# A change to a kernel

A Trainium2 kernel in raw Bass. Each change is traced through the code before it is run; then its result is given, and at the end why.

## The inputs

The reference program's inputs, by name, type and shape:

~~~text
x: float32 [16, 64, 128]
ctx_1024: float32 [16, 64, 128]
_lenS2: int32 [16]
mask_BxSxS2_ik0: int32 [16, 64, 64]
L0_xattn_wq: float32 [128, 128]
L0_xattn_bq: float32 [128]
L0_xattn_wk: float32 [128, 128]
L0_xattn_bk: float32 [128]
L0_xattn_wv: float32 [128, 128]
L0_xattn_bv: float32 [128]
L0_xattn_wo: float32 [128, 128]
L0_xattn_bo: float32 [128]
L0_ffn_router_w: float32 [4, 128, 4]
L0_ffn_router_b: float32 [4, 4]
L0_ffn_ln_g: float32 [4, 4, 128]
L0_ffn_ln_b: float32 [4, 4, 128]
L0_ffn_w1: float32 [4, 4, 128, 512]
L0_ffn_b1: float32 [4, 4, 512]
L0_ffn_w2: float32 [4, 4, 512, 128]
L0_ffn_b2: float32 [4, 4, 128]
L1_xattn_Wq: float32 [128, 128]
L1_xattn_bq: float32 [128]
L1_xattn_Wk: float32 [128, 128]
L1_xattn_bk: float32 [128]
L1_xattn_Wv: float32 [128, 128]
L1_xattn_bv: float32 [128]
L1_xattn_Wo: float32 [128, 128]
L1_xattn_bo: float32 [128]
L1_ffn_gate_w: float32 [128, 8]
L1_ffn_gate_b: float32 [8]
L1_ffn_w1: float32 [8, 128, 512]
L1_ffn_b1: float32 [8, 512]
L1_ffn_w2: float32 [8, 512, 128]
L1_ffn_b2: float32 [8, 128]
L2_xattn_wq: float32 [16, 8, 8]
L2_xattn_bq: float32 [16, 8]
L2_xattn_wk: float32 [16, 8, 8]
L2_xattn_bk: float32 [16, 8]
L2_xattn_wv: float32 [16, 8, 8]
L2_xattn_bv: float32 [16, 8]
L2_xattn_wo: float32 [128, 128]
L2_xattn_bo: float32 [128]
L2_ffn_Wr: float32 [128, 8]
L2_ffn_br: float32 [8]
L2_ffn_W1: float32 [8, 128, 512]
L2_ffn_b1: float32 [8, 512]
L2_ffn_W2: float32 [8, 512, 128]
L2_ffn_b2: float32 [8, 128]
L3_xattn_wq: float32 [128, 128]
L3_xattn_wk: float32 [128, 128]
L3_xattn_wv: float32 [128, 128]
L3_xattn_wo: float32 [128, 128]
L3_xattn_bo: float32 [128]
L3_ffn_Wq: float32 [128, 128]
L3_ffn_Wk: float32 [128, 128]
L3_ffn_Wv: float32 [128, 128]
L3_ffn_Wo: float32 [128, 128]
L3_ffn_g1: float32 [128]
L3_ffn_b1: float32 [128]
L3_ffn_g2: float32 [128]
L3_ffn_b2: float32 [128]
L3_ffn_Wg: float32 [128, 8]
L3_ffn_W1: float32 [8, 128, 64]
L3_ffn_W2: float32 [8, 64, 128]
~~~

## The kernel

This version passes the check below. Parts that the changes do not touch are left out, as marked.

~~~python
from contextlib import ExitStack
import concourse.bass as bass
from concourse import mybir
F32 = mybir.dt.float32
I32 = mybir.dt.int32
ALU = mybir.AluOpType
ACT = mybir.ActivationFunctionType
AX = mybir.AxisListType.X
P = 128
BATCH, SEQ = 16, 64
TILES = BATCH * SEQ // P
HEADS, HD = 16, 8
# ... lines 13 to 17 left out
NEG_CACHE = -1e30 / SCALE
CAPACITY = int(1.25 * BATCH * SEQ / 8)
LAYERS0, E0, E8 = 4, 4, 8
CACHE, SELF = 3, 4
# ... lines 22 to 28 stand in the diff
    with ExitStack() as ctx:
        def sb(name, shape, dt=F32):
            return ctx.enter_context(nc.sbuf_tensor(name, shape, dt))
        def sem(name):
            return ctx.enter_context(nc.semaphore(name))
# ... lines 34 to 43 left out
        ctxT = sb("ctxT", [P, TILES * P])
        keys_all = sb("keys_all", [P, 2, TILES * SEQ])
        cacheV = sb("cacheV", [SEQ, BATCH, P])
        nat = sb("nat", [P, 12, P])
        wat = sb("wat", [P, 20, P])
# ... lines 49 to 55 stand in the diff
        b2_l12 = sb("b2_l12", [E8, 2, P])
        w1c = sb("w1c", [P, E8, FF // E8])
        w2c = sb("w2c", [P, CH, P])
        esel = sb("esel", [E8, E8, FF // E8])
        ident = sb("ident", [P, P])
        ones = sb("ones", [P, P])
# ... lines 62 to 78 left out
        mask = sb("mask", [P, TILES, SEQ], I32)
        kill = [sb(f"kill{i}", [P, SEQ], I32) for i in range(2)]
        xn = [sb(f"xn{i}", [P, P]) for i in range(2)]
        stat = [sb(f"stat{i}", [P, 6]) for i in range(2)]
        mv = [sb(f"mv{i}", [P, 2]) for i in range(2)]
# ... lines 84 to 93 stand in the diff
        probT = sb("probT", [P, HEADS, P])
        smax = sb("smax", [P, HEADS])
        rsum = sb("rsum", [P, HEADS])
        on = sb("on", [P, HEADS, HD])
# ... lines 98 to 110 left out
        seen = sb("seen", [P, TILES, E8])
        comb = sb("comb", [P, TILES, E8])
        combT = sb("combT", [E8, TILES * P])
        ps = ctx.enter_context(nc.psum_tensor("ps", [P, 8, 512], F32))
# ... lines 115 to 135 stand in the diff
        def kview(a, par):
            k = shape(a)[2]
            return kbd[par][:, 0:HEADS * k].rearrange("p (s j k) -> p s j k", s=2, k=k)
        def attention_tiles(a, eng, body):
# ... lines 140 to 150 left out
        def V(a, t):
            return TILES * a + t + 1
        def wait(eng, name, value):
            if not isinstance(value, int) or value > 0:
                eng.wait_ge(S[name], value)
        @block.sync
        def _(sp):
# ... lines 158 to 192 left out
            dst = out.rearrange("b s d -> (b s) d").rearrange("(t p) d -> p t d", p=P)
# ... lines 194 to 198 left out
        def _(pool):
            def ld(dst, src, s="in_bias"):
                pool.dma_start(dst, src).then_inc(S[s], 16)
# ... lines 202 to 209 left out
            pool.affine_select(out=ident[:], in_=ident[:], compare_op=ALU.not_equal, fill=1.0, base=0,
                               pattern=[[-1, P]], channel_multiplier=1).then_inc(S["c_id"], 1)
            pool.affine_select(out=m16[:], in_=m16[:], compare_op=ALU.is_ge, fill=0.0, base=0,
                               pattern=[[-HD, HEADS]], channel_multiplier=1).then_inc(S["c_id"], 1)
            pool.wait_ge(S["c_id"], 2)
            pool.affine_select(out=m16[:], in_=m16[:], compare_op=ALU.is_ge, fill=0.0, base=HD - 1,
                               pattern=[[HD, HEADS]], channel_multiplier=-1).then_inc(S["c_id"], 1)
            ld(bt_rows[0:64, 0, :], A["L0_ffn_b1"].rearrange("l e (c f) -> (l e c) f", f=P))
            ld(bt_rows[64:80, 0, :], A["L0_ffn_ln_g"].rearrange("l e h -> (l e) h"))
            ld(bt_rows[80:96, 0, :], A["L0_ffn_ln_b"].rearrange("l e h -> (l e) h"))
            ld(bt_rows[96:128, 0, :], A["L1_ffn_b1"].rearrange("e (c f) -> (e c) f", f=P))
            ld(bt_rows[0:32, 1, :], A["L2_ffn_b1"].rearrange("e (c f) -> (e c) f", f=P))
            for n, v in enumerate(("bq", "bk")):
                for a, w in enumerate((A[f"L0_xattn_{v}"], A[f"L1_xattn_{v}"], A[f"L2_xattn_{v}"].rearrange("h e -> (h e)"))):
# ... lines 224 to 239 stand in the diff
            ld(rw[:, 0:16].rearrange("p (l e) -> p l e", e=E0), A["L0_ffn_router_w"].rearrange("l h e -> h l e"))
            ld(rw[:, 16:24], A["L1_ffn_gate_w"])
            ld(rw[:, 24:32], A["L2_ffn_Wr"])
            ld(rw[:, 32:40], A["L3_ffn_Wg"])
            ld(b2_l0[:], A["L0_ffn_b2"].rearrange("l e h -> e l h"))
            ld(b2_l12[:, 0, :], A["L1_ffn_b2"])
            ld(b2_l12[:, 1, :], A["L2_ffn_b2"])
            pool.dma_start(cacheV[:], A["ctx_1024"].rearrange("b s d -> s b d")).then_inc(S["in_cv"], 16)
            pool.affine_select(out=tri[:], in_=ones[:], compare_op=ALU.is_ge, fill=0.0, base=0,
                               pattern=[[1, P]], channel_multiplier=-1).then_inc(S["c_pool"], 1)
            pool.affine_select(out=esel[:], in_=esel[:], compare_op=ALU.is_equal, fill=0.0, base=0,
                               pattern=[[-1, E8], [0, FF // E8]], channel_multiplier=1).then_inc(S["c_pool"], 1)
            pool.memset(epow[:, 0:TILES], -0.5).then_inc(S["c_pool"], 1)
            pool.memset(epow[:, TILES:2 * TILES], EPS).then_inc(S["c_pool"], 1)
            pool.memset(neg[:, 0:1], NEG_MASK).then_inc(S["c_pool"], 1)
            pool.memset(neg[:, 1:2], NEG_CACHE).then_inc(S["c_pool"], 1)
            pool.iota(order[:], pattern=[[-1, E8]], base=E8, channel_multiplier=0,
                      allow_small_or_imprecise_dtypes=True).then_inc(S["c_pool"], 1)
            pool.iota(iota_k[:], pattern=[[1, SEQ]], base=0, channel_multiplier=0,
                      allow_small_or_imprecise_dtypes=True).then_inc(S["c_pool"], 1)
# ... lines 260 to 273 stand in the diff
            def power(v, s, e, n, name, val):
                pool.wait_ge(S[name + "mv"], val)
                pool.tensor_tensor(e, v, epow[:, TILES:TILES + n], ALU.add).then_inc(S[name + "ve"], 1)
                pool.wait_ge(S[name + "ve"], val)
                pool.tensor_tensor(s, e, epow[:, 0:n], ALU.pow).then_inc(S[name + "rstd"], 1)
            def attention(a):
# ... lines 280 to 313 stand in the diff
            attention(0)
            norm(0)
            with pool.Fori(0, LAYERS0) as l:
                norm(l + 1)
                pool.tensor_copy(lay_gb[:], bt[:, LNG_L0:LNB_L0 + 16].rearrange("p (w l e) -> p w l e", w=2, e=E0)[:, :, bass.ds(l, 1), :]
# ... lines 319 to 321 left out
                for e in range(E0):
                    g = l * E0 + e
                    if e >= 2:
                        pool.wait_ge(S["e_h"], 8 * (g - 2) + 8)
# ... lines 326 to 333 left out
            pool.wait_ge(S["k_sb"], 8)
            for s in range(2):
                mult(keys_all[:, s], keys_all[:, s], past_k[:].rearrange("p t k -> p (t k)")).then_inc(S["c_cache"], 1)
            pool.wait_ge(S["in_cv"], 16)
            mult(cacheV[:], cacheV[:], past_v[0:SEQ, :, None].broadcast_to([SEQ, BATCH, P])).then_inc(S["c_cache"], 1)
            pool.wait_ge(S["c_cache"], 3)
# ... lines 340 to 343 left out
            pool.wait_ge(S["a_res"], TILES * 5)
            pool.tensor_tensor(x[:], x[:], cur[:], ALU.add).then_inc(S["l3_res"], 1)
        @block.scalar
        def _(act):
# ... lines 348 to 362 stand in the diff
                        wait(act, "a_s", V(a, f) - 2)
                        act.wait_ge(S["a_xT"], V(a, f))
                        turned = bankA[:, 0:P].rearrange("p (b k) -> p b k", b=2)
                        if a == SELF:
                            copy(xnT[par][:], turned[:, :, None, :].broadcast_to([P, 2, 2, SEQ])).then_inc(S["a_xT_sb"], 1)
                        else:
                            copy(xnT[par][:, :, 0, :], turned).then_inc(S["a_xT_sb"], 1)
                    if c is not None:
                        act.wait_ge(S["a_sub"], V(a, c))
                        pv = pview(a, par)
                        act.activation(pv, pv, ACT.Exp, scale=SCALE).then_inc(S["a_exp"], 1)
                    if f is not None:
                        if a >= CACHE:
                            wait(act, "a_kbd", V(a, f) - 2)
                        act.wait_ge(S["a_qk"], V(a, f))
                        q = bankA[:, 0:P].rearrange("p (s k) -> p s k", s=2)
                        for b in range(2):
                            r = slice(64 * b, 64 * b + 64)
                            if a < CACHE:
                                for s in range(2):
                                    last = act.activation(qT[par][r, s, r], q[r, s, :], ACT.Identity,
                                                          bias=bt[r, BQ + 2 * a + s:BQ + 2 * a + s + 1])
                            else:
                                copy(qT[par][r, :, r], q[r, :, :])
# ... lines 387 to 409 stand in the diff
                    act.wait_ge(S["n_T"], 2 * call + g + 1)
                    copy(dst[:, 512 * g:512 * g + 512], ps[:, 6 + g, :]).then_inc(S["n_T_sb"], 1)
            def gates(m, e):
                act.wait_ge(S["g_sub"], m + 1)
                act.activation(g_exp[:, :, 0:e], g_exp[:, :, 0:e], ACT.Exp).then_inc(S["g_ex"], 1)
            def gates_T(m, e):
                for g in range(2):
                    act.wait_ge(S["g_cT"], 2 * m + g + 1)
                    copy(combT[0:e, 512 * g:512 * g + 512], ps[0:e, 6 + g, :]).then_inc(S["g_cT_sb"], 1)
            def hidden(step, parity, col, func, first=False):
                if not first:
                    wait(act, "e_y", step - 1)
                for c in range(CH):
                    act.wait_ge(S["e_h"], 4 * step + c + 1)
                    act.activation(hs[parity][:, c, :], hid[c], func, bias=lay_b1[:, col + c:col + c + 1]).then_inc(S["e_h_sb"], 1)
            def biases(col, n, count, used=None):
                if used is not None:
                    act.wait_ge(S["e_h_sb"], used)
                    act.nop(nofuse=True)
# ... lines 429 to 434 stand in the diff
                biases(B1_L0 + 16 * l, 16, l + 1)
                gates(l, E0)
                for s in range(2 * E0):
                    hidden(8 * l + s, s % 2, s // 2 * CH, ACT.Gelu, first=(s < 2))
                    if s == 0:
# ... lines 440 to 445 stand in the diff
                biases(table, CH, laid, CH * base)
                hidden(base, 0, 0, ACT.Relu)
                gates_T(m, E8)
# ... lines 449 to 457 left out
            for s in range(2):
                for c in range(CH):
                    act.wait_ge(S["l3_h"], 4 * s + c + 1)
                    act.activation(hs[s][:, c, :], hid[c], ACT.Relu).then_inc(S["l3_h_sb"], 1)
                if s == 0:
                    gates_T(6, E8)
        @block.tensor
        def _(pe):
# ... lines 466 to 472 stand in the diff
                last = pe.transpose(ps[:, 5 + t // 4, (t % 4) * P:(t % 4 + 1) * P], ctx_tok[:, t, :], ident[:])
# ... lines 474 to 527 stand in the diff
                            ch = 4 * q + k
                            last = pe.transpose(ps[:, 4 + q % 2, k * P:(k + 1) * P], prob[par][:, ch * P:(ch + 1) * P], ident[:])
# ... lines 530 to 536 stand in the diff
                    chunks = 4 * GROUPS[a]
                    w = HEADS * (HD + 1) // chunks
                    v = vca[o] if a == CACHE else vbd[o]
# ... lines 540 to 543 left out
                    last.then_inc(S["a_o"], 1)
                def out_T(p):
                    pe.wait_ge(S["a_on"], V(a, p))
                    pe.transpose(bankB[:, 256:384], on[:].rearrange("p h d -> p (h d)"), ident[:]).then_inc(S["a_oT"], 1)
                def out_y(p):
# ... lines 549 to 576 stand in the diff
                for g in range(2):
                    for k in range(4):
                        last = pe.transpose(ps[:, 6 + g, k * P:(k + 1) * P], src[:, 4 * g + k, :], ident[:])
# ... lines 580 to 603 left out
            def hidden(step, half, slot, loads, src, first=False):
                if half == 0:
                    pe.wait_ge(S["in_w1" + "ab"[slot]], loads)
                for c in range(CH):
                    if not first:
                        wait(pe, "e_h_sb", 4 * step + c - 3)
                    pe.matmul(hid[c], lhsT=w1s[slot][:, c * P:(c + 1) * P], rhs=src[:, 512 * half:512 * half + 512],
                              start=True, stop=True).then_inc(S["e_h"], 1)
            def outputs(step, half, slot, loads, first=False):
                pe.wait_ge(S["e_h_sb"], 4 * step + 4)
                if half == 0:
                    pe.wait_ge(S["in_w2" + "ab"[slot]], loads)
                if not first:
                    wait(pe, "e_acc", step - 1)
                for k in range(4):
                    for c in range(CH):
                        last = pe.matmul(ps[:, 4 + half, k * P:(k + 1) * P], lhsT=hs[half][:, c, k * P:(k + 1) * P],
# ... lines 621 to 626 stand in the diff
                turn_tokens(2 * l + 1, xh)
                router(curT, bass.ds(l * E0, E0), E0)
                for s in range(2 * E0 + 1):
                    if s < 2 * E0:
                        e = s // 2
                        if s % 2 == 0:
                            pe.wait_ge(S["e_xe"], E0 * l + e + 1)
                        hidden(8 * l + s, s % 2, e % 2, 16 * (2 * l + e // 2 + 1), xe[e % 2], first=(s == 0))
                    if s == 0:
                        gates_T(l, E0)
                        gated_bias(b2_l0[:, bass.ds(l, 1), :].rearrange("e o h -> e (o h)"), E0)
                    else:
                        outputs(8 * l + s - 1, (s - 1) % 2, (s - 1) // 2 % 2, 16 * (2 * l + (s - 1) // 4 + 1), first=(s < 3))
                pe.wait_ge(S["g_init"], l + 1)
# ... lines 641 to 646 stand in the diff
                hidden(base, 0, 0, 16 * (base // 4 + 1), xhT)
                if m == 4:
                    rank()
# ... lines 650 to 676 left out
            for s in range(2):
# ... lines 678 to 689 left out
                last.then_inc(S["l3_y"], 1)
        @block.vector
        def _(dve):
            def link(ins, name, value):
                ins.then_inc(S[name], 1)
                dve.wait_ge(S[name], value)
            dve.wait_ge(S["c_id"], 3)
            dve.tensor_reduce(m8[:], m16[:].rearrange("p (i j) -> p j i", j=HEADS // 2), AX, ALU.add).then_inc(S["c_dve"], 1)
            dve.wait_ge(S["in_wt"], 16 * 20)
            for n in range(3):
                dve.tensor_tensor(nat[:, 4 + n, :].rearrange("p (h d) -> p h d", d=HD),
# ... lines 701 to 707 stand in the diff
                r = slice(64 * b, 64 * b + 64)
                dve.tensor_copy(len_half[r, :], len_f[r, :].rearrange("p (t b) -> p b t", b=2)[:, b]).then_inc(S["c_past"], 1)
            dve.wait_ge(S["c_past"], 2)
            dve.tensor_tensor(past_k[:], iota_k[:, None, :].broadcast_to([P, TILES, SEQ]),
                              len_half[:, :, None].broadcast_to([P, TILES, SEQ]), ALU.is_lt).then_inc(S["c_past"], 1)
            dve.tensor_tensor(past_v[:], iota_p[:, 0:1].broadcast_to([P, BATCH]), len_f[:], ALU.is_lt).then_inc(S["c_past"], 1)
            dve.tensor_scalar(kill_cache[:], iota_k[:], len_max[:, 0:1], None, ALU.is_ge).then_inc(S["c_past"], 1)
            dve.wait_ge(S["in_x"], 16)
            dve.wait_ge(S["in_mask"], 16)
            def attention(a):
                src = cur if a == SELF else x
                def stats(t, par):
                    link(dve.bn_stats(stat[par][:], src[:, bass.ds(t, 1), :].rearrange("p o d -> p (o d)")), "a_stat", V(a, t))
                    dve.nop(nofuse=True)
                    dve.bn_aggr(mv[par][:], stat[par][:]).then_inc(S["a_mv"], 1)
                def normal(t, par):
                    dve.wait_ge(S["a_mv"], V(a, t))
                    dve.wait_ge(S["a_rstd"], V(a, t))
                    wait(dve, "a_xT", V(a, t) - 2)
                    o = dve.tensor_scalar(xn[par][:], src[:, bass.ds(t, 1), :].rearrange("p o d -> p (o d)"),
# ... lines 728 to 739 stand in the diff
                                               0, None, ALU.is_equal), "a_kill", c + 1)
                        dve.nop(nofuse=True)
                        link(dve.copy_predicated(s, kill[par][:, None, None, :].broadcast_to(full),
                                                 neg[:, 0:1, None, None].broadcast_to(full)), "a_masked", c + 1)
# ... lines 744 to 749 left out
                    if a > 0 or not isinstance(c, int) or c >= 1:
                        dve.wait_ge(S["a_pT"], GROUP_BASE[a] + (GROUPS[a] * (c - 1) + 1 if not isinstance(c, int) or c >= 1 else 0))
                    dve.tensor_tensor(pview(a, par), s, mx[:, :, :, None].broadcast_to([P, n, j, k]), ALU.subtract
                                      ).then_inc(S["a_sub"], 1)
                def out_norm(p):
                    dve.wait_ge(S["a_o"], V(a, p))
                    o = bankB[:, 0:HEADS * (HD + 1)].rearrange("p (h w) -> p h w", w=HD + 1)
# ... lines 757 to 780 stand in the diff
                        dve.wait_ge(S["a_bo"], V(a, p))
# ... lines 782 to 801 stand in the diff
                for t in range(TILES):
                    last = dve.bn_stats(stat8[:, t, :], src[:, t, :])
                link(last, "n_stat", k + 1)
                dve.nop(nofuse=True)
# ... lines 806 to 812 left out
            def gate(m, e, bias, ranked=False):
                full = [P, TILES, e]
# ... lines 815 to 882 left out
            link(dve.tensor_tensor(x[:], x[:], cur[:], ALU.add), "l0_x", 1)
            for a, m, base in ((1, 4, STEP_L1), (2, 5, STEP_L2)):
# ... lines 885 to 896 left out
                dve.wait_ge(S["e_acc"], base + 2 * E8)
            attention(CACHE)
            norm(7, x, cur).then_inc(S["n_done"], 1)
# ... lines 900 to 908 stand in the diff
            for s in range(2):
                for c in range(CH):
                    k = 4 * s + c
                    dve.wait_ge(S["l3_h_sb"], k + 1)
                    dve.wait_ge(S["l3_gate"], k + 1)
                    dve.tensor_tensor(hs[s][:, c, :], ps[:, 4 + k % 2, :], hs[s][:, c, :], ALU.mult).then_inc(S["l3_gated"], 1)
                dve.wait_ge(S["l3_res"], 1)
                dve.wait_ge(S["l3_y"], s + 1)
                dve.tensor_tensor(x[:, 4 * s:4 * s + 4, :], ps[:, 6 + s, :].rearrange("p (t d) -> p t d", d=P),
                                  x[:, 4 * s:4 * s + 4, :], ALU.add).then_inc(S["l3_x"], 1)
BIAS_LOADS = 5 + 12 + 1 + 3 + 4 + 4 + 3 + 4 + 3
GATE_LINKS = 17
def kernel(**inputs):
# ... lines 922 to 931 left out
    shape = tuple(inputs["x"].shape)
# ... lines 933 to 936 left out
~~~

## The check

Each version is built for the chip and then run in the instruction-level simulator with its race detector on. The run must end, and the outputs must be finite and agree with the reference within bounds. A version can fail by a data race, a semaphore race, a deadlock, NaN or inf, wrong values, a read of memory that it has not written, or a refusal by the build. The simulator fills memory that was never written with NaN and refuses most reads of bytes that still belong to an earlier tile.

## Change 1, to the kernel above

~~~diff
--- before.py
+++ after.py
@@ -22,7 +22,7 @@
 GROUPS = [2, 2, 2, 4, 2]
 GROUP_BASE = [TILES * sum(GROUPS[:a]) for a in range(5)]
 B1_L0, LNG_L0, LNB_L0, B1_L1 = 0, 64, 80, 96
-B1_L2, BQ, BK = 128, 160, 166
+B1_L2, BQ, BK, BV = 128, 160, 166, 172
 STEP_L1 = 2 * LAYERS0 * E0
 STEP_L2 = STEP_L1 + 2 * E8
 def build(nc, A, out):
@@ -49,7 +49,10 @@
         rows8 = sb("rows8", [P, 3, HD])
         bt_rows = sb("bt_rows", [P, 2, P])
         bt = sb("bt", [P, 256])
-        bcast = sb("bcast", [P, 11, P])
+        bcast = sb("bcast", [P, 4, P])
+        bo = sb("bo", [1, 4, P])
+        out_bias = sb("out_bias", [P, 4, P])
+        bv_wide = sb("bv_wide", [P, 3, P])
         rbias = sb("rbias", [P, 4 * E0 + 2 * E8])
         rw = sb("rw", [P, 4 * E0 + 3 * E8])
         b2_l0 = sb("b2_l0", [E0, LAYERS0, P])
@@ -84,10 +87,10 @@
         ve = [sb(f"ve{i}", [P, 1]) for i in range(2)]
         rstd = [sb(f"rstd{i}", [P, 1]) for i in range(2)]
         xnT = [sb(f"xnT{i}", [P, 2, 2, SEQ]) for i in range(2)]
-        kvT = [sb(f"kvT{i}", [P, 2, 2, SEQ]) for i in range(2)]
         qT = [sb(f"qT{i}", [P, 2, P]) for i in range(2)]
         kT = [sb(f"kT{i}", [P, 2, SEQ]) for i in range(2)]
         kbd = [sb(f"kbd{i}", [P, HEADS * P]) for i in range(2)]
+        values_all = sb("values_all", [P, BATCH, HEADS // 2, 2 * (HD + 1)])
         vbd = [sb(f"vbd{i}", [P, 2, HEADS // 2, 2 * (HD + 1)]) for i in range(2)]
         vca = [sb(f"vca{i}", [P, 2, HEADS, HD + 1]) for i in range(2)]
         prob = [sb(f"prob{i}", [P, HEADS * P]) for i in range(2)]
@@ -115,21 +118,21 @@
         hid = [ps[:, c, :] for c in range(4)]
         bankA, bankB = ps[:, 6, :], ps[:, 7, :]
         names = """in_x in_ctx in_wt in_bias in_w2nd in_mask in_w1a in_w1b in_w2a in_w2b
-            c_id0 c_id c_pool c_dve c_bd c_past c_cache c_wT c_w_sb c_bT c_b_sb c_cT c_c_sb
+            c_id0 c_id c_pool c_dve c_bd c_past c_cache c_wT c_w_sb c_bvw c_bT c_b_sb c_cT c_c_sb
             a_stat a_mv a_ve a_rstd a_xn a_xT a_xT_sb a_qk a_qk_sb a_kv a_kbd a_vpast a_v a_s a_kill a_masked a_max a_sub a_exp
             a_pT a_pT_sb a_o a_rs a_on a_oT a_oT_sb a_y a_res a_aff
             n_stat n_mv n_ve n_rstd n_aff n_done n_T n_T_sb g_logits g_ln g_sub g_ex g_comb g_rank g_cT g_cT_sb g_b2 g_init
-            k_ps k_sb a_bo e_xe e_h e_h_sb e_y e_acc l0_x l3_res l3_gate l3_gated l3_h l3_h_sb l3_y l3_x stored""".split()
+            k_ps k_sb v_ps v_sb a_vb ob_ps ob_sb a_vm a_bo e_xe e_h e_h_sb e_y e_acc l0_x l3_res l3_gate l3_gated l3_h l3_h_sb l3_y l3_x stored""".split()
         names += ["in_cv", 'g_csum', 'lay_pool', 'lay_act']
         S = {n: sem(n) for n in names}
         block = ctx.enter_context(nc.Block())
         def shape(a):
             return (4, 4, P) if a == CACHE else (2, 8, SEQ)
-        def sview(a):
+        def sview(a, par):
             n, j, k = shape(a)
-            return ps[:, 0:n, :].rearrange("p i (j k) -> p i j k", k=k)
-        def vps(a):
-            return bankA[:, 2 * P:4 * P] if a == CACHE else ps[:, 2, 0:2 * P]
+            b0 = 0 if a == CACHE else 2 * par
+            return ps[:, b0:b0 + n, :].rearrange("p i (j k) -> p i j k", k=k)
+        tile_values = bankA[:, 2 * P:4 * P]
         def pview(a, par):
             n, j, k = shape(a)
             return prob[par][:, 0:HEADS * k].rearrange("p (i j k) -> p i j k", i=n, k=k)
@@ -224,16 +227,15 @@
                     row0 = 32 + 6 * n + 2 * a
                     for half in range(2):
                         ld(bt_rows[row0:row0 + 2, 1, 64 * half:64 * half + 64], w.rearrange("(s d) -> s d", s=2))
+            for a, w in enumerate((A["L0_xattn_bv"], A["L1_xattn_bv"], A["L2_xattn_bv"].rearrange("h e -> (h e)"))):
+                ld(bt_rows[44 + a:45 + a, 1, :], w.rearrange("(a n) -> a n", a=1))
             def every(v):
                 return v.partition_broadcast(P)
             ld(len_i[:], every(A["_lenS2"]))
-            ld(bcast[:, 0, :], every(A["L0_xattn_bv"]))
-            ld(bcast[:, 1, :], every(A["L1_xattn_bv"]))
-            ld(bcast[:, 2, :], every(A["L2_xattn_bv"].rearrange("h e -> (h e)")))
             for n, v in enumerate(("g1", "b1", "g2", "b2")):
-                ld(bcast[:, 3 + n, :], every(A[f"L3_ffn_{v}"]))
+                ld(bcast[:, n, :], every(A[f"L3_ffn_{v}"]))
             for l in range(4):
-                ld(bcast[:, 7 + l, :], every(A[f"L{l}_xattn_bo"]))
+                ld(bo[:, l, :], A[f"L{l}_xattn_bo"].rearrange("(a n) -> a n", a=1))
             ld(rbias[:, 0:16], every(A["L0_ffn_router_b"].rearrange("l e -> (l e)")))
             ld(rbias[:, 16:24], every(A["L1_ffn_gate_b"]))
             ld(rbias[:, 24:32], every(A["L2_ffn_br"]))
@@ -260,14 +262,14 @@
             pool.iota(iota_p[:], pattern=[[0, 1]], base=0, channel_multiplier=1,
                       allow_small_or_imprecise_dtypes=True).then_inc(S["c_pool"], 1)
             for i in range(2):
-                pool.memset(vbd[i][:], 0.0).then_inc(S["c_pool"], 1)
                 pool.memset(vca[i][:], 1.0).then_inc(S["c_pool"], 1)
-            pool.wait_ge(S["c_pool"], 13)
-            for i in range(2):
-                pool.memset(vbd[i][0:SEQ, :, :, HD:HD + 1], 1.0).then_inc(S["c_pool"], 1)
-                pool.memset(vbd[i][SEQ:P, :, :, 2 * HD + 1:2 * HD + 2], 1.0).then_inc(S["c_pool"], 1)
-            pool.wait_ge(S["c_pool"], 17)
-            pool.wait_ge(S["c_c_sb"], 2)
+            pool.memset(values_all[:], 0.0).then_inc(S["c_pool"], 1)
+            pool.wait_ge(S["c_pool"], 12)
+            pool.memset(values_all[0:SEQ, :, :, HD:HD + 1], 1.0).then_inc(S["c_pool"], 1)
+            pool.memset(values_all[SEQ:P, :, :, 2 * HD + 1:2 * HD + 2], 1.0).then_inc(S["c_pool"], 1)
+            pool.wait_ge(S["c_pool"], 14)
+            pool.wait_ge(S["c_b_sb"], 1)
+            pool.tensor_copy(bv_wide[:], bt[:, BV:BV + 3, None].broadcast_to([P, 3, P])).then_inc(S["c_bvw"], 1)
             pool.wait_ge(S["c_dve"], 1)
             def mult(o, a, b):
                 return pool.tensor_tensor(o, a, b, ALU.mult)
@@ -280,34 +282,38 @@
                 def body(f, s, c, p, nn, par):
                     if f is not None:
                         wait(pool, "a_s", V(a, f) - 2)
-                        if a < CACHE:
-                            tile = ctxT[:, bass.ds(f * P, P)].rearrange("p (b k) -> p b k", b=2)
-                            pool.tensor_copy(kvT[par][:], tile[:, :, None, :].broadcast_to([P, 2, 2, SEQ])).then_inc(S["a_kv"], 1)
                         kv, full = kview(a, par), [P, 2, HEADS // 2, SEQ]
                         hm = m8[:, None, :, None].broadcast_to(full)
                         if a <= CACHE:
                             old = keys_all[:, :, bass.ds(f * SEQ, SEQ)]
                             last = mult(kv[:, :, :, 0:SEQ], old[:, :, None, :].broadcast_to(full), hm)
-                        if a >= CACHE:
-                            pool.wait_ge(S["a_qk_sb"], V(a, f))
-                            k0 = SEQ if a == CACHE else 0
-                            last = mult(kv[:, :, :, k0:k0 + SEQ], kT[par][:, :, None, :].broadcast_to(full), hm)
-                        last.then_inc(S["a_kbd"], 1)
+                        if a < CACHE:
+                            last.then_inc(S["a_kbd"], 1)
                         if a != SELF:
                             pool.wait_ge(S["a_xn"], V(a, f))
                             tile = x[:, bass.ds(f, 1), :]
-                            pool.tensor_tensor(tile, tile, bcast[:, 7 + a:8 + a, :], ALU.add).then_inc(S["a_bo"], 1)
+                            pool.tensor_tensor(tile, tile, out_bias[:, a:a + 1, :], ALU.add).then_inc(S["a_bo"], 1)
+                    if nn is not None:
+                        o = 1 - par
+                        power(mv[o][:, 1:2], rstd[o][:], ve[o][:], 1, "a_", V(a, nn))
+                    if f is not None and a >= CACHE:
+                        pool.wait_ge(S["a_qk_sb"], V(a, f))
+                        k0 = SEQ if a == CACHE else 0
+                        mult(kv[:, :, :, k0:k0 + SEQ], kT[par][:, :, None, :].broadcast_to(full), hm).then_inc(S["a_kbd"], 1)
+                    if c is not None and a < CACHE:
+                        wait(pool, "a_o", V(a, c) - 2)
+                        pool.nop(nofuse=True)
+                        pool.tensor_copy(vbd[par][:], values_all[:, bass.ds(c * 2, 2), :, :]).then_inc(S["a_vb"], 1)
                     if c is not None and a == CACHE:
                         wait(pool, "a_o", V(a, c) - 2)
                         pool.nop(nofuse=True)
                         pool.tensor_copy(vca[par][0:SEQ, :, :, 0:HD],
                                          cacheV[:, bass.ds(c * 2, 2), :].rearrange("k b (h d) -> k b h d", d=HD)
                                          ).then_inc(S["a_vpast"], 1)
-                    if nn is not None:
-                        o = 1 - par
-                        power(mv[o][:, 1:2], rstd[o][:], ve[o][:], 1, "a_", V(a, nn))
                 if a < CACHE:
                     pool.wait_ge(S["k_sb"], 2 * (a + 1))
+                if a < SELF:
+                    pool.wait_ge(S["ob_sb"], a + 1)
                 attention_tiles(a, pool, body)
             def norm(k):
                 power(mv8[:, :, 1], rstd8[:], ve8[:], TILES, "n_", k + 1)
@@ -348,15 +354,37 @@
             def copy(o, i):
                 return act.activation(o, i, ACT.Copy)
             act.wait_ge(S["c_bT"], 1)
-            copy(bt[:], ps[:, 4, 0:256]).then_inc(S["c_b_sb"], 1)
+            copy(bt[:], bankB[:, 0:256]).then_inc(S["c_b_sb"], 1)
             act.wait_ge(S["c_b_sb"], 1)
             for g in range(2):
                 act.wait_ge(S["c_cT"], g + 1)
                 copy(ctxT[:, 512 * g:512 * g + 512], ps[:, 5 + g, :]).then_inc(S["c_c_sb"], 1)
-            for g in range(3):
+            def weights(g):
                 act.wait_ge(S["c_wT"], g + 1)
-                dst = wat[:, [0, 8, 12][g]:[0, 8, 12][g] + 4, :]
-                copy(dst, ps[:, g, :].rearrange("p (m n) -> p m n", n=P)).then_inc(S["c_w_sb"], 1)
+                slot = [0, 8, 12][g]
+                copy(wat[:, slot:slot + 4, :], (bankB if g else ps[:, 0, :]).rearrange("p (m n) -> p m n", n=P)
+                     ).then_inc(S["c_w_sb"], 1)
+            def context(a):
+                act.wait_ge(S["k_ps"], a + 1)
+                for s in range(2):
+                    if a == CACHE:
+                        copy(keys_all[:, s], ps[:, 4 + s, :]).then_inc(S["k_sb"], 1)
+                    else:
+                        act.activation(keys_all[:, s], ps[:, 4 + s, :], ACT.Identity,
+                                       bias=bt[:, BK + 2 * a + s:BK + 2 * a + s + 1]).then_inc(S["k_sb"], 1)
+                if a < CACHE:
+                    for g in range(4):
+                        act.wait_ge(S["v_ps"], 4 * a + g + 1)
+                        for half in range(2):
+                            r = slice(64 * half, 64 * half + 64)
+                            v = ps[r, g, :].rearrange("p (b c g d) -> p b c g d", b=4, g=2, d=HD)[:, :, :, half, :]
+                            last = copy(values_all[r, 4 * g:4 * g + 4, :, (HD + 1) * half:(HD + 1) * half + HD], v)
+                        last.then_inc(S["v_sb"], 1)
+                act.wait_ge(S["ob_ps"], a + 1)
+                copy(out_bias[:, a, :], bankA[:, 0:P]).then_inc(S["ob_sb"], 1)
+            weights(0)
+            act.wait_ge(S["c_pool"], 14)
+            context(0)
             def attention(a):
                 def body(f, s, c, p, nn, par):
                     if f is not None:
@@ -387,23 +415,33 @@
                         if a >= CACHE:
                             last = copy(kT[par][:], bankA[:, P:2 * P].rearrange("p (s k) -> p s k", s=2))
                         last.then_inc(S["a_qk_sb"], 1)
+                    if s is not None and a >= CACHE:
+                        act.wait_ge(S["a_vm"], TILES * (a - CACHE) + s + 1)
+                        wait(act, "a_o", V(a, s) - 2)
+                        o = 1 - par
+                        if a == CACHE:
+                            last = copy(vca[o][SEQ:P, :, :, 0:HD],
+                                        tile_values[SEQ:P, :].rearrange("p (b h d) -> p b h d", b=2, d=HD))
+                        else:
+                            for half in range(2):
+                                r = slice(64 * half, 64 * half + 64)
+                                last = copy(vbd[o][r, :, :, (HD + 1) * half:(HD + 1) * half + HD],
+                                            tile_values[r, :].rearrange("p (b c g d) -> p b c g d", b=2, g=2, d=HD)
+                                            [:, :, :, half, :])
+                        last.then_inc(S["a_v"], 1)
+                    def turned_probs(q):
+                        act.wait_ge(S["a_pT"], GROUP_BASE[a] + GROUPS[a] * c + q + 1)
+                        copy(probT[:, 4 * q:4 * q + 4, :], ps[:, 4 + q % 2, :].rearrange("p (c n) -> p c n", n=P)
+                             ).then_inc(S["a_pT_sb"], 1)
+                    if c is not None:
+                        wait(act, "a_o", V(a, c) - 1)
+                        turned_probs(0)
                     if p is not None:
                         act.wait_ge(S["a_oT"], V(a, p))
                         copy(oT[:], bankB[:, 256:384]).then_inc(S["a_oT_sb"], 1)
                     if c is not None:
-                        wait(act, "a_o", V(a, c) - 1)
-                        for q in range(GROUPS[a]):
-                            act.wait_ge(S["a_pT"], GROUP_BASE[a] + GROUPS[a] * c + q + 1)
-                            copy(probT[:, 4 * q:4 * q + 4, :], ps[:, 4 + q % 2, :].rearrange("p (c n) -> p c n", n=P)
-                                 ).then_inc(S["a_pT_sb"], 1)
-                if a <= CACHE:
-                    act.wait_ge(S["k_ps"], a + 1)
-                    for s in range(2):
-                        if a == CACHE:
-                            copy(keys_all[:, s], ps[:, s, :]).then_inc(S["k_sb"], 1)
-                        else:
-                            act.activation(keys_all[:, s], ps[:, s, :], ACT.Identity,
-                                           bias=bt[:, BK + 2 * a + s:BK + 2 * a + s + 1]).then_inc(S["k_sb"], 1)
+                        for q in range(1, GROUPS[a]):
+                            turned_probs(q)
                 attention_tiles(a, act, body)
             def transposed(call, dst):
                 for g in range(2):
@@ -429,6 +467,8 @@
                 act.activation(lay_b1[:, 0:n], bt[:, bass.ds(col, n)], ACT.Copy).then_inc(S["lay_act"], 1)
                 act.wait_ge(S["lay_act"], count)
             attention(0)
+            context(1)
+            weights(1)
             with act.Fori(0, LAYERS0) as l:
                 transposed(2 * l, curT)
                 transposed(2 * l + 1, xhT)
@@ -440,6 +480,9 @@
                         gates_T(l, E0)
             for a, m, base, table in ((1, 4, STEP_L1, B1_L1), (2, 5, STEP_L2, B1_L2)):
                 attention(a)
+                context(a + 1)
+                if a == 1:
+                    weights(2)
                 transposed(m + 4, xhT)
                 gates(m, E8)
                 laid = LAYERS0 + E8 * (m - 4) + 1
@@ -466,7 +509,7 @@
             pe.wait_ge(S["c_id"], 3)
             pe.wait_ge(S["in_bias"], 16 * BIAS_LOADS)
             for n in range(2):
-                last = pe.transpose(ps[:, 4, n * P:(n + 1) * P], bt_rows[:, n, :], ident[:])
+                last = pe.transpose(bankB[:, n * P:(n + 1) * P], bt_rows[:, n, :], ident[:])
             last.then_inc(S["c_bT"], 1)
             pe.wait_ge(S["in_ctx"], 16)
             for t in range(TILES):
@@ -474,54 +517,83 @@
                 if t % 4 == 3:
                     last.then_inc(S["c_cT"], 1)
             pe.wait_ge(S["in_wt"], 16 * 20)
-            pe.wait_ge(S["c_bd"], 3)
-            for m in range(12):
-                last = pe.transpose(ps[:, m // 4, (m % 4) * P:(m % 4 + 1) * P], nat[:, m, :], ident[:])
-                if m % 4 == 3:
-                    last.then_inc(S["c_wT"], 1)
-            pe.wait_ge(S["c_w_sb"], 3)
+            def weights(g):
+                if g == 1:
+                    pe.wait_ge(S["c_bd"], 3)
+                for m in range(4):
+                    last = pe.transpose((bankB if g else ps[:, 0, :])[:, m * P:(m + 1) * P], nat[:, 4 * g + m, :], ident[:])
+                last.then_inc(S["c_wT"], 1)
+            def context(a):
+                wk, wv, wo = (wat[:, 4 * a + n, :] for n in (1, 2, 3))
+                seqs = ctxT[:].rearrange("p (t b k) -> p b t k", b=2, k=SEQ)
+                for s in range(2):
+                    for b in range(2):
+                        last = pe.matmul(ps[64 * b:64 * b + 64, 4 + s, :].rearrange("p (t k) -> p t k", k=SEQ),
+                                         lhsT=(ident if a == CACHE else wk)[:, 64 * s:64 * s + 64], rhs=seqs[:, b],
+                                         start=True, stop=True)
+                last.then_inc(S["k_ps"], 1)
+                if a < CACHE:
+                    for b in range(BATCH):
+                        for half in range(2):
+                            last = pe.matmul(ps[64 * half:64 * half + 64, b // 4, (b % 4) * P:(b % 4 + 1) * P],
+                                             lhsT=ctxT[:, SEQ * b:SEQ * b + SEQ], rhs=wv, start=True, stop=True)
+                        if b % 4 == 3:
+                            last.then_inc(S["v_ps"], 1)
+                    if a == 0:
+                        pe.wait_ge(S["c_bvw"], 1)
+                    pe.matmul(bankA[:, 0:P], lhsT=bv_wide[:, a, :], rhs=wo, start=True, stop=False)
+                pe.matmul(bankA[:, 0:P], lhsT=ones[0:1, :], rhs=bo[:, a, :], start=(a == CACHE), stop=True
+                          ).then_inc(S["ob_ps"], 1)
+            def context_read(a):
+                pe.wait_ge(S["k_sb"], 2 * a + 2)
+                if a < CACHE:
+                    pe.wait_ge(S["v_sb"], 4 * a + 4)
+                pe.wait_ge(S["ob_sb"], a + 1)
+            weights(0)
+            pe.wait_ge(S["c_w_sb"], 1)
             pe.wait_ge(S["c_c_sb"], 2)
             pe.wait_ge(S["c_b_sb"], 1)
+            context(0)
+            context_read(0)
             def attention(a):
                 wq, wk, wv, wo = (wat[:, 4 * a + n, :] for n in range(4))
                 def front_x(f, par):
                     pe.wait_ge(S["a_xn"], V(a, f))
                     wait(pe, "a_qk_sb", V(a, f) - 1)
-                    if a == CACHE:
-                        wait(pe, "a_v", V(a, f) - 2)
+                    if a >= CACHE:
+                        wait(pe, "a_v", TILES * (a - CACHE) + f - 1)
                     pe.transpose(bankA[:, 0:P], xn[par][:], ident[:]).then_inc(S["a_xT"], 1)
                 def front_qk(f, par):
-                    pe.wait_ge(S["a_xT_sb"], V(a, f))
                     for n, w in enumerate((wq, wk) if a >= CACHE else (wq,)):
                         for s in range(2):
                             for b in range(2):
                                 last = pe.matmul(bankA[64 * b:64 * b + 64, n * P + 64 * s:n * P + 64 * s + 64],
                                                  lhsT=w[:, 64 * s:64 * s + 64], rhs=xnT[par][:, b, 0, :], start=True, stop=True)
                     last.then_inc(S["a_qk"], 1)
-                def score(s, o, f):
+                def new_values(s, o):
+                    for b in range(2):
+                        dst = tile_values[:, b * P:(b + 1) * P]
+                        if a == CACHE:
+                            last = pe.matmul(dst[SEQ:P, :], lhsT=xnT[o][:, b, 0, :], rhs=wv, start=True, stop=True)
+                        else:
+                            last = pe.matmul(dst, lhsT=xnT[o][:, b, :, :].rearrange("p d k -> p (d k)"), rhs=wv,
+                                             start=True, stop=True)
+                    last.then_inc(S["a_vm"], 1)
+                def score(s, o):
                     pe.wait_ge(S["a_kbd"], V(a, s))
-                    wait(pe, "a_sub", V(a, s) - 1)
-                    wait(pe, "a_v", V(a, s) - 1)
-                    if a == CACHE and f is not None:
-                        pe.wait_ge(S["a_qk_sb"], V(a, f))
-                    if a < CACHE:
-                        pe.wait_ge(S["a_kv"], V(a, s))
-                    src = kvT[o] if a < CACHE else xnT[o]
-                    for b in range(2):
-                        if a == CACHE:
-                            pe.matmul(vps(a)[SEQ:P, b * P:(b + 1) * P], lhsT=src[:, b, 0, :], rhs=wv, start=True, stop=True)
-                        else:
-                            pe.matmul(vps(a)[:, b * P:(b + 1) * P], lhsT=src[:, b, :, :].rearrange("p d k -> p (d k)"),
-                                      rhs=wv, start=True, stop=True)
+                    pe.wait_ge(S["a_qk_sb"], V(a, s))
+                    if a == CACHE:
+                        wait(pe, "a_sub", V(a, s) - 1)
+                    else:
+                        wait(pe, "a_sub", V(a, s) - 2)
                     kv, (n, j, k) = kview(a, o), shape(a)
                     for i in range(n):
                         half, h0 = i * j // 8, i * j % 8
-                        last = pe.matmul(sview(a)[:, i, :, :], lhsT=qT[o][:, half, :], rhs=kv[:, half, h0:h0 + j, :],
+                        last = pe.matmul(sview(a, o)[:, i, :, :], lhsT=qT[o][:, half, :], rhs=kv[:, half, h0:h0 + j, :],
                                          start=True, stop=True)
                     last.then_inc(S["a_s"], 1)
-                def turn(c, par):
-                    pe.wait_ge(S["a_exp"], V(a, c))
-                    for q in range(GROUPS[a]):
+                def turn(c, par, groups):
+                    for q in groups:
                         done = GROUP_BASE[a] + GROUPS[a] * c + q
                         wait(pe, "a_pT_sb", done - 1)
                         for k in range(4):
@@ -530,7 +602,10 @@
                         last.then_inc(S["a_pT"], 1)
                 def values(p, o):
                     pe.wait_ge(S["a_pT_sb"], GROUP_BASE[a] + GROUPS[a] * (p + 1))
-                    pe.wait_ge(S["a_v"], V(a, p))
+                    if a >= CACHE:
+                        pe.wait_ge(S["a_v"], TILES * (a - CACHE) + p + 1)
+                    else:
+                        pe.wait_ge(S["a_vb"], V(a, p))
                     if a == CACHE:
                         pe.wait_ge(S["a_vpast"], p + 1)
                     wait(pe, "a_res", V(a, p) - 1)
@@ -549,28 +624,27 @@
                     pe.wait_ge(S["a_oT_sb"], V(a, p))
                     pe.matmul(bankB[:, 384:512], lhsT=oT[:], rhs=wo, start=True, stop=True).then_inc(S["a_y"], 1)
                 def body(f, s, c, p, nn, par):
+                    if s is not None:
+                        score(s, 1 - par)
                     if f is not None:
                         front_x(f, par)
                     if p is not None:
                         values(p, 1 - par)
                     if f is not None:
+                        pe.wait_ge(S["a_xT_sb"], V(a, f))
+                    if s is not None and a >= CACHE:
+                        new_values(s, 1 - par)
+                    if f is not None:
                         front_qk(f, par)
+                    if c is not None:
+                        pe.wait_ge(S["a_exp"], V(a, c))
+                        turn(c, par, (0,))
                     if p is not None:
                         out_T(p)
-                    if s is not None:
-                        score(s, 1 - par, f)
+                    if c is not None:
+                        turn(c, par, range(1, GROUPS[a]))
                     if p is not None:
                         out_y(p)
-                    if c is not None:
-                        turn(c, par)
-                if a <= CACHE:
-                    seqs = ctxT[:].rearrange("p (t b k) -> p b t k", b=2, k=SEQ)
-                    for s in range(2):
-                        for b in range(2):
-                            last = pe.matmul(ps[64 * b:64 * b + 64, s, :].rearrange("p (t k) -> p t k", k=SEQ),
-                                             lhsT=(ident if a == CACHE else wk)[:, 64 * s:64 * s + 64], rhs=seqs[:, b],
-                                             start=True, stop=True)
-                    last.then_inc(S["k_ps"], 1)
                 attention_tiles(a, pe, body)
                 pe.wait_ge(S["a_res"], TILES * (a + 1))
             def turn_tokens(call, src):
@@ -621,6 +695,10 @@
                                          rhs=w2s[slot][:, c, :], start=(c == 0), stop=(c == CH - 1))
                 last.then_inc(S["e_y"], 1)
             attention(0)
+            context(1)
+            weights(1)
+            context_read(1)
+            pe.wait_ge(S["c_w_sb"], 2)
             with pe.Fori(0, LAYERS0) as l:
                 pe.wait_ge(S["n_done"], l + 2)
                 turn_tokens(2 * l, cur)
@@ -641,6 +719,11 @@
             for a, m, base in ((1, 4, STEP_L1), (2, 5, STEP_L2)):
                 pe.wait_ge(S["e_acc"], base)
                 attention(a)
+                context(a + 1)
+                if a == 1:
+                    weights(2)
+                context_read(a + 1)
+                pe.wait_ge(S["c_w_sb"], 3)
                 pe.wait_ge(S["n_done"], m + 2)
                 turn_tokens(m + 4, xh)
                 router(xhT, slice(16 + 8 * (m - 4), 24 + 8 * (m - 4)), E8)
@@ -701,7 +784,7 @@
                                   rows8[:, n:n + 1, :].broadcast_to([P, HEADS, HD]),
                                   m16[:, :, None].broadcast_to([P, HEADS, HD]), ALU.mult).then_inc(S["c_bd"], 1)
             dve.wait_ge(S["in_bias"], 16 * BIAS_LOADS)
-            dve.wait_ge(S["c_pool"], 17)
+            dve.wait_ge(S["c_pool"], 14)
             link(dve.tensor_copy(len_f[:], len_i[:]), "c_dve", 2)
             link(dve.tensor_reduce(len_max[:], len_f[:], AX, ALU.max), "c_dve", 3)
             for b in range(2):
@@ -728,12 +811,12 @@
                                           mv[par][:, 0:1], rstd[par][:, 0:1], ALU.subtract, ALU.mult)
                     if a == SELF:
                         link(o, "a_aff", 2 * t + 1)
-                        link(dve.tensor_tensor(xn[par][:], xn[par][:], bcast[:, 3, :], ALU.mult), "a_aff", 2 * t + 2)
-                        o = dve.tensor_tensor(xn[par][:], xn[par][:], bcast[:, 4, :], ALU.add)
+                        link(dve.tensor_tensor(xn[par][:], xn[par][:], bcast[:, 0, :], ALU.mult), "a_aff", 2 * t + 2)
+                        o = dve.tensor_tensor(xn[par][:], xn[par][:], bcast[:, 1, :], ALU.add)
                     o.then_inc(S["a_xn"], 1)
                 def softmax_head(c, par):
                     dve.wait_ge(S["a_s"], V(a, c))
-                    s, (n, j, k) = sview(a), shape(a)
+                    s, (n, j, k) = sview(a, par), shape(a)
                     full = [P, n, j, SEQ]
                     if a == 1:
                         link(dve.tensor_scalar(kill[par][:], mask[:, bass.ds(c, 1), :].rearrange("p o k -> p (o k)"),
@@ -757,24 +840,6 @@
                     link(dve.reciprocal(rsum[:], o[:, :, HD]), "a_rs", V(a, p))
                     dve.tensor_tensor(on[:], o[:, :, 0:HD], rsum[:, :, None].broadcast_to([P, HEADS, HD]), ALU.mult
                                       ).then_inc(S["a_on"], 1)
-                def value_slot(c, o):
-                    dve.wait_ge(S["a_s"], V(a, c))
-                    wait(dve, "a_o", V(a, c) - (2 if a == CACHE else 1))
-                    ps_v = vps(a)
-                    if a == CACHE:
-                        last = dve.tensor_copy(vca[o][SEQ:P, :, :, 0:HD],
-                                               ps_v[SEQ:P, :].rearrange("p (b h d) -> p b h d", b=2, d=HD))
-                    else:
-                        for half in range(2):
-                            r = slice(64 * half, 64 * half + 64)
-                            dst = vbd[o][r, :, :, (HD + 1) * half:(HD + 1) * half + HD]
-                            v = ps_v[r, :].rearrange("p (b c g d) -> p b c g d", b=2, g=2, d=HD)[:, :, :, half, :]
-                            if a == SELF:
-                                last = dve.tensor_copy(dst, v)
-                            else:
-                                bv = bcast[r, a, :].rearrange("p (c g d) -> p c g d", g=2, d=HD)[:, None, :, half, :]
-                                last = dve.tensor_tensor(dst, v, bv.broadcast_to([SEQ, 2, HEADS // 2, HD]), ALU.add)
-                    last.then_inc(S["a_v"], 1)
                 def residual(p):
                     dve.wait_ge(S["a_y"], V(a, p))
                     if a != SELF:
@@ -782,20 +847,16 @@
                     tile = src[:, bass.ds(p, 1), :].rearrange("p o d -> p (o d)")
                     dve.tensor_tensor(tile, bankB[:, 384:512], tile, ALU.add).then_inc(S["a_res"], 1)
                 def body(f, s, c, p, nn, par):
-                    if c is not None and a == CACHE:
-                        value_slot(c, par)
                     if c is not None:
                         softmax_head(c, par)
-                    if p is not None:
-                        out_norm(p)
-                    if c is not None and a != CACHE:
-                        value_slot(c, par)
                     if nn is not None:
                         stats(nn, 1 - par)
                     if p is not None:
-                        residual(p)
+                        out_norm(p)
                     if nn is not None:
                         normal(nn, 1 - par)
+                    if p is not None:
+                        residual(p)
                 attention_tiles(a, dve, body)
                 dve.wait_ge(S["a_res"], TILES * (a + 1))
             def norm(k, src, dst):
@@ -900,9 +961,9 @@
             dve.wait_ge(S["n_done"], 8)
             attention(SELF)
             link(norm(8, cur, xh), "n_aff", TILES + 2)
-            for v, op in ((5, ALU.mult), (6, ALU.add)):
+            for v, op in ((2, ALU.mult), (3, ALU.add)):
                 last = dve.tensor_tensor(xh[:], xh[:], bcast[:, v:v + 1, :].broadcast_to([P, TILES, P]), op)
-                if v == 5:
+                if v == 2:
                     link(last, "n_aff", TILES + 3)
             last.then_inc(S["n_done"], 1)
             gate(6, E8, None)
~~~

### Trace

1. Hunks in order.
- `BV` = 172 added to the `bt` columns.
- `bcast` shrinks to 4 rows; `bo`, `out_bias` and `bv_wide` are new.
- `kvT` goes; `values_all` [P,16,8,18] arrives.
- Semaphores `c_bvw v_ps v_sb a_vb ob_ps ob_sb a_vm` are new; `sview` takes `par` (banks 0-1 or 2-3); `vps` becomes `tile_values` (bank 6, columns 256:512).
- Loads: three bv rows into `bt_rows` 44:47, four `bo` rows.
- Pool: `c_pool` count 14, `bv_wide` copy, new body order, `vbd` copied from `values_all`.
- ACT: `weights`, `context`, new-value copies, split `turned_probs`.
- PE: bias transpose to bank 7, staged `weights`/`context`, new body order.
- DVE: `value_slot` removed, body reordered, `bcast` indices 0..3.

2. Counts. `c_pool`: tri, esel, four memsets, two iotas, `iota_p` make 9; `vca` twice 11; `values_all` 12; two ones-memsets 14. Both waits match. `in_bias`: 5 row loads, 12 bq/bk, 1 length, 3 bv, 4 L3, 4 bo, then the rest: each bv load replaces one broadcast load, so `BIAS_LOADS` holds.

3. Bias rows: `32 + 6*n + 2*a` uses 32..43, so 44..46 are free; transposed into `bt` column 128+44 = 172 = `BV`. Is the unwritten remainder of `bt_rows` a NaN source? Rows above 43 were in the old transpose too; their initial write lies in left-out lines. Three of those rows are now loaded instead, so no new unwritten row arises.

4. Startup order. PE puts `bt` in bank 7, context transposes in 5 and 6, weights(0) in bank 0. Then it waits `c_w_sb` 1, `c_c_sb` 2, `c_b_sb` 1, so the ACT reads of all four banks end before `context(0)` writes 0-6. ACT waits `c_pool` 14 before writing `values_all`, so the zeros and ones precede the values. PE waits `c_bvw`; Pool needs `c_b_sb` for it, which ACT gives without needing `context`. No cycle. `bo` is covered by the PE's `in_bias` wait.

5. Weights by layer. weights(0) fills slots 0..3, weights(1) 8..11, weights(2) 12..15; slots 4..7 are not produced by a transpose, so their load is in left-out lines behind `in_wt`. `context(1)` uses slots 5,6,7. `context(2)` uses 9,10,11 after `c_w_sb` 2. `context(3)` uses `ident`. attention(3) follows `c_w_sb` 3. Only group 1 holds `nat[:, 4 + n]`, and `if g == 1` waits `c_bd` 3. ACT calls in the same order: context(1), weights(1), context(2), weights(2), context(3).

6. Context values. Batch b writes bank b//4, columns (b%4)*128, both 64-row halves, each a complete start/stop matmul. `v_ps` reaches 4a+g+1 per bank. ACT takes `[64,4,8,8]` into columns 0..7 or 9..16 of 18; the ones sit in 8 (lower rows) and 17 (upper). Layout agrees. For `out_bias`, bv_wide.T @ wo then a K=1 `ones` by `bo` add; for CACHE only the second, with `start=(a == CACHE)`. Normalised probabilities sum to one, so moving bv past the softmax keeps the value.

7. Does `context(1)` overwrite live data? PE ends attention with `a_res` TILES*(a+1). That follows the last `a_y`, which follows every `a_vb`, `a_kbd`, `a_sub` and `a_pT_sb` of the layer, so `keys_all`, `values_all` and all banks are free. On the reading side Pool waits `k_sb` 2*(a+1) and `ob_sb` a+1; ACT posts `ob_sb` after the value copies, and the Trainium skill's PSUM page makes ScalarE's queue strict FIFO with increments firing at instruction completion. Later bank users are held by `context_read` (`v_sb` 4a+4, `ob_sb`) and `c_w_sb`.

8. Score banks. Trip f: s=f-1 uses `1 - par` = s%2, c=f-2 uses `par` = c%2. score(2) writes banks 0-1, last read for tile 0; `a_sub` V(a,2)-2 is exactly tile 0's subtraction. score(7) waits tile 5. CACHE uses banks 0-3 for every tile and waits V-1. Turns use 4-5, disjoint.

9. Bank 6 in CACHE and SELF. front_x(f) waits `a_qk_sb` f-1 and `a_v` f-1, i.e. tiles 0..f-2 evacuated. new_values(s) follows `a_xT_sb`(f). Could ACT read `tile_values` while front_qk writes the bank? ACT waits `a_qk`(f) for its q copy before it reaches the s block, so no overlap. The next front_x waits for both evacuations.

10. The drain trip is sharper: s=7, f None, so neither `a_xT_sb` nor front_x's `a_v` wait runs. new_values(7) overwrites what ACT copies for tile 6. `a_qk_sb`(7) precedes that copy on ACT, so it proves nothing. But values(5) runs earlier in this PE body and waits `a_pT_sb` through tile 5; ACT posts those in trip 7, after the s=6 copy. That wait closes it.

11. `a_s` now fires before new_values(s) reads `xnT[o]`. Can ACT overwrite that buffer at f=s+2 after only `a_s`? It also does `act.wait_ge(S["a_xT"], V(a, f))`, and that transpose is issued on PE after new_values(s); TensorE's page states MATMULs complete in program order. Safe.

12. Value slots. Pool waits `a_o` V(a,c)-2 before `vbd[par]`; PE waits `a_vb` V(a,p). ACT's `vca[o]`/`vbd[o]`, o = s%2, waits `a_o` V(a,s)-2. SELF writes only values into `vbd`; the zeros and ones remain from attention(2), which wrote both slots. `a_v` counts only CACHE and SELF, matching `TILES * (a - CACHE) + p + 1`.

13. Deadlock, middle trip f=4, s=3, c=2, p=1, nn=5. PE score(3) needs kbd(3) and, in CACHE, `a_sub`(2), from DVE's first action. Pool does power(5), needing DVE stats after softmax_head(2), then kbd(4) after `a_qk_sb`(4). PE values(1) needs last-trip results. ACT: xT, exp, qk, new values, turned_probs(0), oT, the rest. PE: turn group 0, out_T(1), remaining turns, out_y. Group 1 waits for all earlier-tile copies, group 2 for group 0, group 3 for group 1, which ACT gives after oT. out_T needs `a_on`, and DVE's out_norm waits for another engine only through `a_o`. DVE normal(5) needs Pool's power and `a_xT`(3), last trip. No cycle. First trip: negative waits are skipped by `wait`.

14. `rstd` reuse in SELF has no Pool `a_xn` wait. Pool waits `a_mv`(nn), posted by DVE after normal(nn-2) on its FIFO, so the read precedes.

15. Legality: no GpSimd access to PSUM; ACT reads PSUM and writes SBUF at equal start partitions 0 or 64; matmul outputs start at 0 or 64. SBUF grows 9216 bytes per partition (9216+2048+2048+1536-3584-2048); the total cannot be formed. Seven extra semaphores leave the list below the 256 on the core, of which some are reserved.

16. Forecast: no fault was found. The riskiest access is new_values(7) over bank 6 in the drain trip, closed by `pe.wait_ge(S["a_pT_sb"], GROUP_BASE[a] + GROUPS[a] * (p + 1))`. The version is expected to pass; residual doubt lies in left-out lines.

Verdict before the run: it passes the check (chance of passing: 82 in 100).

### Result

The version passed the check.

## Why change 1 passed

A near version failed with a data race:

~~~text
PsumBankConflict: PSUM bank conflict (core 0): DVE READ(ps) and the earlier PE WRITE(ps) both use PSUM bank 6, partitions 64-95, and nothing orders them: the earlier instruction is PE instruction #2463 and engine DVE is only synchronized with PE instructions through #2455.
Prior Instruction I-4369 :  PE Matmult out=[dt.float32@ps_set+265408:[[4096, 64], [1, 64]]] in=[dt.float32@xnT1_set+128:[[256, 128], [1, 64]], dt.float32@wat_set+1728:[[2560, 128], [1, 64]]] start_tensor_calc=True stop_tensor_calc=True tile_size=(128, 64) tile_position=(0, 64)  update:S[a_qk]++1
[cut]
~~~

From that version to this one:

~~~diff
--- before.py
+++ after.py
@@ -416,4 +416,18 @@
                             last = copy(kT[par][:], bankA[:, P:2 * P].rearrange("p (s k) -> p s k", s=2))
                         last.then_inc(S["a_qk_sb"], 1)
+                    if s is not None and a >= CACHE:
+                        act.wait_ge(S["a_vm"], TILES * (a - CACHE) + s + 1)
+                        wait(act, "a_o", V(a, s) - 2)
+                        o = 1 - par
+                        if a == CACHE:
+                            last = copy(vca[o][SEQ:P, :, :, 0:HD],
+                                        tile_values[SEQ:P, :].rearrange("p (b h d) -> p b h d", b=2, d=HD))
+                        else:
+                            for half in range(2):
+                                r = slice(64 * half, 64 * half + 64)
+                                last = copy(vbd[o][r, :, :, (HD + 1) * half:(HD + 1) * half + HD],
+                                            tile_values[r, :].rearrange("p (b c g d) -> p b c g d", b=2, g=2, d=HD)
+                                            [:, :, :, half, :])
+                        last.then_inc(S["a_v"], 1)
                     def turned_probs(q):
                         act.wait_ge(S["a_pT"], GROUP_BASE[a] + GROUPS[a] * c + q + 1)
@@ -827,18 +841,4 @@
                     dve.tensor_tensor(on[:], o[:, :, 0:HD], rsum[:, :, None].broadcast_to([P, HEADS, HD]), ALU.mult
                                       ).then_inc(S["a_on"], 1)
-                def value_slot(s, o):
-                    dve.wait_ge(S["a_vm"], TILES * (a - CACHE) + s + 1)
-                    wait(dve, "a_o", V(a, s) - 2)
-                    if a == CACHE:
-                        dve.tensor_copy(vca[o][SEQ:P, :, :, 0:HD],
-                                        tile_values[SEQ:P, :].rearrange("p (b h d) -> p b h d", b=2, d=HD)
-                                        ).then_inc(S["a_v"], 1)
-                    else:
-                        for half in range(2):
-                            r = slice(64 * half, 64 * half + 64)
-                            last = dve.tensor_copy(vbd[o][r, :, :, (HD + 1) * half:(HD + 1) * half + HD],
-                                                   tile_values[r, :].rearrange("p (b c g d) -> p b c g d", b=2, g=2, d=HD)
-                                                   [:, :, :, half, :])
-                        last.then_inc(S["a_v"], 1)
                 def residual(p):
                     dve.wait_ge(S["a_y"], V(a, p))
@@ -854,6 +854,4 @@
                     if p is not None:
                         out_norm(p)
-                    if s is not None and a >= CACHE:
-                        value_slot(s, 1 - par)
                     if nn is not None:
                         normal(nn, 1 - par)
~~~

The tightest spot is bank 6. In one PE trip `new_values(s, 1 - par)` fills `tile_values` (bank 6) and `front_qk(f, par)` then writes the same bank. A reader released by `a_vm` alone can start while those matmuls run.

In this version ACT reads `tile_values` below `act.wait_ge(S["a_qk"], V(a, f))` and the q and k copies of the same trip, so `front_qk` is finished. The next bank 6 write, `front_x`, waits `wait(pe, "a_v", TILES * (a - CACHE) + f - 1)`.

The near version read it on DVE in `value_slot`, after `a_vm` and `a_o` only. The message fits. The prior matmul updates `a_qk`; its `wat` offset 1728 is 13*128 + 64, the CACHE layer's `wk`. With two weights, two `s` and two `b`, `front_qk` is eight matmuls, and #2463 - 8 = #2455, the last PE instruction DVE knew of: the end of `new_values`. The DVE read is likely the `tensor_copy` from `tile_values[SEQ:P, :]`; the message cuts off its instruction.

The rule comes from the message and the skill's PSUM page: two engines on one bank and 32-partition quadrant need an order, even at different columns.

On a chip. No chip run of this version is shown, and a pass in the simulator leaves that open.

The trace in hindsight. The forecast was right. Step 9 decided it: it asked whether ACT could read `tile_values` during `front_qk` and closed that with ACT's `a_qk` wait, the wait absent from the near version's `value_slot`. Step 16 ranked the drain trip as riskiest; the near run shows the ordinary trip of step 9, and step 10's closure also holds.

Steps 8 to 13 assume the s = f-1, c = f-2, p = f-3 schedule, whose lines (`attention_tiles`) are left out. Steps 3 and 5 rest on left-out initial writes and loads. The pass settles, for the simulator, the unwritten `bt_rows` doubt, the slots 4..7 load and the SBUF total that step 15 could not form.

To carry over. When matmul results share a PSUM bank and 32-partition quadrant with matmuls issued just after them, and PE does not wait for the reader in between, check that the reading engine waits for the last of those later matmuls, not merely for the semaphore of the data it reads.
